# A change to a kernel

A Trainium2 kernel in raw Bass. Each change is traced through the code before it is run; then its result is given, and at the end why.

## The inputs

The reference program's inputs, by name, type and shape:

~~~text
x: float32 [625, 256]
src: int32 [10000]
dst: int32 [10000]
edge_type_16: int32 [10000]
edge_weight: float32 [10000]
edge_weight1: float32 [10000, 1]
node_vec: float32 [625]
L0_gnn_W0: float32 [512, 256]
L0_gnn_b0: float32 [256]
L0_gnn_W1: float32 [512, 256]
L0_gnn_b1: float32 [256]
L0_gnn_W2: float32 [512, 256]
L0_gnn_b2: float32 [256]
L0_gnn_Wf: float32 [1024, 256]
L0_gnn_bf: float32 [256]
L1_gnn_weight: float32 [16, 256, 256]
L1_gnn_gate_weight: float32 [16, 256, 1]
L2_gnn_Wp: float32 [128, 256]
L2_gnn_bp: float32 [128]
L2_gnn_W1: float32 [256, 128]
L2_gnn_b1: float32 [256]
L2_gnn_W2: float32 [256, 128]
L2_gnn_b2: float32 [256]
L3_gnn_gat_w: float32 [256, 256]
L3_gnn_gat_a_src: float32 [4, 64]
L3_gnn_gat_a_tgt: float32 [4, 64]
L3_gnn_gat_b: float32 [256]
L3_gnn_ln_local_g: float32 [256]
L3_gnn_ln_local_b: float32 [256]
L3_gnn_ln_global_g: float32 [256]
L3_gnn_ln_global_b: float32 [256]
L3_gnn_ln2_g: float32 [256]
L3_gnn_ln2_b: float32 [256]
L3_gnn_in_proj_w: float32 [512, 256]
L3_gnn_conv_w: float32 [256, 4]
L3_gnn_conv_b: float32 [256]
L3_gnn_x_proj_w: float32 [48, 256]
L3_gnn_dt_proj_w: float32 [256, 16]
L3_gnn_dt_proj_b: float32 [256]
L3_gnn_A_log: float32 [256, 16]
L3_gnn_D_param: float32 [256]
L3_gnn_out_proj_w: float32 [256, 256]
L3_gnn_wl: float32 [256, 256]
L3_gnn_wg: float32 [256, 256]
L3_gnn_ff1_w: float32 [512, 256]
L3_gnn_ff1_b: float32 [512]
L3_gnn_ff2_w: float32 [256, 512]
L3_gnn_ff2_b: float32 [256]
~~~

## The kernel

This version passes the check below. Parts that the changes do not touch are left out, as marked.

~~~python
from contextlib import ExitStack
import numpy as np
import concourse.bass as bass
from concourse import mybir
ALU = mybir.AluOpType
ACT = mybir.ActivationFunctionType
F32 = mybir.dt.float32
F16 = mybir.dt.float16
BF16 = mybir.dt.bfloat16
I32 = mybir.dt.int32
AX_X = mybir.AxisListType.X
ds = bass.ds
N = 625
T = 125
NT = N // T
NP = N + 1
E = 10000
ET = E // T
D = 256
C = D // 128
R = 16
Q = 128
NH, FH = 4, 64
NS = 16
RK = 16
DB = RK + 2 * NS
K4 = 4
EPS = 1e-5
BANK = 512
FAR = -1.0e30
PC = {}
at = 0
for name, n in [("b0", 2), ("b1", 2), ("b2", 2), ("bp", 1), ("conv_w", 8), ("conv_b", 2), ("dt_b", 2),
                ("A_log", 32), ("D", 2), ("ff1_b", 4)]:
    PC[name] = at
    at += n
PCOLS = at
ROW = {name: i for i, name in enumerate(["bf", "b1", "b2", "gat_b", "lnl_g", "lnl_b", "lng_g", "lng_b", "ln2_g",
                                         "ln2_b", "ff2_b", "a_src", "a_tgt"])}
NROW = len(ROW)
A1_WORDS = 19656
BANKED = ((0, 2), (2, 4), (4, NT))
W0SCALE = 16.0
HALVES = ((0, 0), (0, 1), (1, 0))
WSCALE = 256.0
GT = 4
GROUPS = ET // GT
LOW = NT // 2
UN = 4
MT = 5
MGROUPS = ET // MT
MRING = 4 * MT
RING = 2 * GT
ARING = 4 * GT
EARLY = 3
X_ROWS = list(range(RK)) * 2 + list(range(RK, DB)) * 3
W3 = {}
at = 0
for name, n in [("gat", C * D), ("in", C * 2 * D), ("out", C * D), ("wl", C * D), ("wg", C * D),
                ("ff1", C * 2 * D), ("ff2", 2 * C * D)]:
    W3[name] = at
    at += n
W3COLS = at
def pieces(lo, hi):
    out = []
    while lo < hi:
        end = min(hi, (lo // BANK + 1) * BANK)
        out.append((lo, end))
        lo = end
    return out
def gnn_kernel(nc, x_in, edge_int, edge_flt, noise, pcols_in, rows_in, w0_in, w1_in, gw_in, w2_in, w3_in, xw_in, dtw_in,
               out, table):
    ctx = ExitStack()
    with ctx:
        def sb(name, shape, dt=F32):
            return ctx.enter_context(nc.sbuf_tensor(name, shape, dt))
        sems = {}
        def S(name):
            if name not in sems:
                sems[name] = ctx.enter_context(nc.semaphore(name))
            return sems[name]
        ident = sb("ident", [128, 128])
        ones = sb("ones", [128, 1], F16)
        iota = sb("iota", [128, NP], F16)
        pcol = sb("pcol", [128, 1])
        ncol = sb("ncol", [128, NT])
        edgei = sb("edgei", [T, 3, ET], I32)
        edgef = sb("edgef", [T, 3, ET])
        edgew = sb("edgew", [T, 2, ET])
        idx = sb("idx", [T, ET], I32)
        x = sb("x", [T, NT, D])
        CT = sb("CT", [T, NT, N])
# ... lines 93 to 111 left out
        pick = sb("pick", [128, 2 * NS], BF16)
        span = sb("span", [ET, 2])
        spans = sb("spans", [1, 3, GROUPS])
        reached = sb("reached", [1, GROUPS, NT + 2], I32)
        A0 = sb("A0", [128, ET * NP // 2])
        A1 = sb("A1", [128, A1_WORDS + NT * D])
        hn = A1[0:T, A1_WORDS:A1_WORDS + NT * D].rearrange("p (s n) -> p s n", s=NT)
        spans_m = A1[0:1, 19584:19584 + 3 * MGROUPS].rearrange("p (k g) -> p k g", k=3)
        reached_m = A1[0:1, 3072:3072 + MGROUPS * (NT + 2)].bitcast(I32).rearrange("p (g k) -> p g k", g=MGROUPS)
        PS = ctx.enter_context(nc.psum_tensor("PS", [128, 8 * BANK], F32))
        def a0(lo, n, rows_=128):
            return A0[0:rows_, lo:lo + n]
        def a1(lo, n, rows_=128):
            return A1[0:rows_, lo:lo + n]
        def cut(ap, k):
            return ap.rearrange("p (k n) -> p k n", k=k)
        ohd = A0[0:T, :].bitcast(F16)
        w_first, w_last = a1(10120, 3072), a1(13980, 2048)
        w_first16 = A1[:, 0:3072].bitcast(F16).rearrange("p (l k n) -> p l k n", l=3, k=2)
# ... lines 131 to 134 left out
               for l in range(4)]
        g = A1[0:T, 10120:11400].bitcast(F16).rearrange("p (k s n) -> p k s n", k=2, s=NT)
        ohs = [A1[0:T, at_ + NP // 2 * j:at_ + NP // 2 * (j + 1)].bitcast(F16)
               for at_ in (17025, 6370) for j in range(ARING // 2)]
        tmp = cut(a1(11400, 1250), C)
        idxf = a1(13900, ET, T)
        rcB = a1(12650, N)
        zB = a1(13275, N)
        CTn = A1[0:T, 13900:17025].bitcast(F16).rearrange("p (k s n) -> p k s n", k=2, s=NT)
        CTn_parts = [((0, 2), cut(a1(17025, 1250, T), 2)), ((2, 4), cut(a1(18275, 1250, T), 2)),
                     ((4, 5), cut(a1(11400, 625, T), 1))]
        wring = a1(0, 2048).rearrange("p (j c n) -> p j c n", j=4, c=C)
        hT = cut(a1(2048, 1250), C)
        gate = a1(3298, NT * R, T).rearrange("p (s r) -> p s r", s=NT)
        ystage = a1(3378, 2 * NT * D, T).rearrange("p (j s n) -> p j s n", j=2, s=NT)
        w16 = [A1[:, 5938 + 512 * j:5938 + 512 * j + 512].bitcast(F16)
                      .rearrange("p (k c n) -> p k c n", k=2, c=C) for j in range(4)]
        hT16 = A1[:, 7986:7986 + 1250].bitcast(F16).rearrange("p (k c s n) -> p k c s n", k=2, c=C, s=NT)
        GR = 40
        GG = 5
        gath = [a1(D * j if j < 8 else 10880 + D * (j - 8), D, T) for j in range(GR)]
        def gath_of(i, j):
            return A1[0:T, ds(i * A1_WORDS + D * j, D)] if j < NT else gath[j]
        hilo = [A1[0:T, at_ + D * j:at_ + D * j + D].bitcast(F16).rearrange("p (k n) -> p k n", k=2)
                for at_, n in ((3378, 14), (2048, 4), (19072, 2)) for j in range(n)]
        gw = gw_sb[:, :].rearrange("p (c r) -> p c r", c=C)
        AwTf = a1(6962, NT * N, T)
        AwT = cut(AwTf, NT)
        wohs = [A1[0:T, at_ + NP * j:at_ + NP * j + NP].bitcast(F16).rearrange("p (k n) -> p k n", k=2)
                for at_ in (6962, 3378) for j in range(RING // 2)]
        wsplit = cut(a1(9500, 2 * ET, T), 2)
        wsplit16 = a1(9660, ET // 2, T).bitcast(F16)
        keyB = a1(3378, N, T)
        junk = a1(4003, N, T)
        low = a1(4628, N, T)
        rankB = a1(5253, N, T)
        w2 = a1(10087, 768)
        w3 = a1(10880, W3COLS)
        rows_late = a1(16000, (NROW - EARLY) * D).rearrange("p (r n) -> p r n", n=D)
        qT = a1(0, N)
        hpT = a1(625, N)
        hpn = a1(1250, NT * Q, T).rearrange("p (s n) -> p s n", s=NT)
        aggT = a1(625, N)
        P = a0(0, 12500, T).rearrange("p (s h n) -> p s h n", s=NT, h=NH)
        V = a0(12500, 5000, T).rearrange("p (j h n) -> p j h n", j=2, h=NH)
        stgt = a0(17500, 2500, T).rearrange("p (h n) -> p h n", h=NH)
        far = cut(a0(20000, NT * N, T), NT)
        trow = a0(23125, N, NH)
        wprod = cut(a1(5938, C * D), C)
        projn = a1(0, NT * NH * 65, T).rearrange("p (s h f) -> p s h f", s=NT, h=NH)
        hl = cut(a1(3378, NT * D, T), NT)
        sa = cut(a1(5938, NT * D, T), NT)
        sb_ = hl
        ha = cut(a1(8498, NT * D, T), NT)
        ssrc = small[:, 0:20].rearrange("p (s h) -> p s h", s=NT)
        m1 = small[:, 25:26]
        gm = small[:, 26:27]
        minus_gm = small[:, 27:28]
        den = small[:, 30:50].rearrange("p (s h) -> p s h", s=NT)
        den_flat = small[:, 30:50]
        mx = den
        PT = A1[0:T, 7218:7218 + 1563].bitcast(F16)[:, 0:NT * N].rearrange("p (s n) -> p s n", s=NT)
# ... lines 197 to 222 left out
        def row(name):
            i = ROW[name]
            src = rows_early[:, i:i + 1, :] if i < EARLY else rows_late[:, i - EARLY:i - EARLY + 1, :]
            return src[0:T].to_broadcast([T, NT, D])
        def pc(name, c=0):
            return pcols[:, PC[name] + c:PC[name] + c + 1]
        def W(name, n):
            return w3[:, W3[name]:W3[name] + n]
        def nat(b, s):
            return PS[0:T, b * BANK + s * D:b * BANK + s * D + D]
        def nat_all(b):
            return PS[0:T, b * BANK:b * BANK + NT * D].rearrange("p (s n) -> p s n", s=NT)
        def adjacency(lo, hi):
            return PS[0:T, 128 * lo:128 * hi].rearrange("p (b n) -> p b n", n=128)[:, :, 0:T]
        def squares(flat, lo, hi):
            return flat[:, T * lo:T * hi].rearrange("p (b n) -> p b n", n=T)
        def tr(b, c, rows_=128):
            return PS[0:rows_, (b + 2 * c) * BANK:(b + 2 * c) * BANK + N]
        EXP_ORDER = (1, 0, 2, 3, 4)
        POOL_TILES, DVE_TILES, P_ORDER = (0, 3), (1, 2, 4), (1, 0, 2, 3, 4)
# ... lines 243 to 245 left out
        def _(sp):
# ... lines 247 to 260 left out
            def store_rows(r, j):
                sp.wait_ge(S("y_act"), r + 1)
                sp.wait_ge(S("y_dve"), r + 1)
                sp.dma_start(table[ds(r, 1)].rearrange("r (p s) n -> p (r s) n", s=NT),
                             ystage[:, j % 2]).then_inc(S(f"y_stored{j % 2}"), 16)
            with sp.Fori(0, R // 4 - 1) as i:
                for j in range(4):
                    sp.wait_ge(S("wlow_ready"), i * 4 + j + 1)
                    sp.dma_start(wring[:, j], w1_in[:, ds(i * 4 + j + 4, 1)].rearrange("p r c n -> p (r c) n")
                                 ).then_inc(S(f"wr_in{j}"), 16)
                    store_rows(i * 4 + j, j)
            for j in range(4):
                store_rows(R - 4 + j, j)
            for j in range(2):
                sp.wait_ge(S(f"y_stored{j}"), 16 * R // 2)
            sp.sem_inc(S("table_ready"), 1)
            sp.wait_ge(S("lo_ready"), ET)
            sp.dma_start(w3, w3_in).then_inc(S("w3_in"), 16)
            sp.dma_start(rows_late, rows_in[EARLY:NROW].partition_broadcast(128)).then_inc(S("rows_late_in"), 16)
            sp.wait_ge(S("hn_ready"), 3)
            sp.dma_start(xw, xw_in).then_inc(S("xw_in"), 16)
            sp.wait_ge(S("out_ready"), 1)
            sp.dma_start(out.rearrange("(s p) f -> p s f", p=T), x[:, :, :]).then_inc(S("out_done"), 16)
            sp.wait_ge(S("out_done"), 16)
        @block.gpsimd
        def _(pool):
            pool.iota(iota[:, :], pattern=[[1, NP]], base=0, channel_multiplier=0,
                      allow_small_or_imprecise_dtypes=True).then_inc(S("iota_ready"), 1)
            pool.iota(pcol[:, :], pattern=[[1, 1]], base=0, channel_multiplier=1,
                      allow_small_or_imprecise_dtypes=True).then_inc(S("iota_ready"), 1)
            pool.iota(ncol[:, :], pattern=[[T, NT]], base=0, channel_multiplier=1,
                      allow_small_or_imprecise_dtypes=True).then_inc(S("iota_ready"), 1)
            pool.memset(zero[:, :], 0.0).then_inc(S("constants_ready"), 1)
            pool.memset(ones[:, :], 1.0).then_inc(S("constants_ready"), 1)
            pool.wait_ge(S("w0_in"), 32)
            for l in range(3):
                wl = cut(w_first[:, 1024 * l:1024 * l + 1024], 2)
                pool.tensor_tensor(wl[:, 0], wl[:, 0], wl[:, 1], ALU.subtract).then_inc(S("wd_ready"), 1)
            pool.wait_ge(S("w0_high"), 2)
            pool.tensor_tensor(w_first16[:, :, 1], cut(w_first, 3), w_first16[:, :, 0], ALU.subtract
                               ).then_inc(S("w0_low"), 1)
            pool.tensor_tensor(w_last16[:, 1], w_last, w_last16[:, 0], ALU.subtract).then_inc(S("w0_low"), 1)
            pool.wait_ge(S("idx_ready"), 1)
            pool.wait_ge(S("table_ready"), 1)
            for t in range(ET):
                if t == GR:
                    pool.wait_ge(S("gathered0"), 16 * GG)
                if t >= GR + NT:
                    pool.wait_ge(S("lo_ready"), t - GR + 1)
                pool.indirect_dma_start(gath_of(t // GR, t % GR), None, table.rearrange("r n f -> (r n) f"),
                                        bass.IndirectOffsetOnAxis(idx[:, t:t + 1], 0)
                                        ).then_inc(S(f"gathered{t % GR // GG}"), 16)
            for s in POOL_TILES:
                pool.wait_ge(S("e_exp"), EXP_ORDER.index(s) + 1)
                pool.tensor_tensor(P[:, s], P[:, s], CT[:, s:s + 1].to_broadcast([T, NH, N]), ALU.mult
                                   ).then_inc(S("p_pool"), 1)
            for n in range(NS):
                for c in range(C):
                    k = C * n + c
                    pool.wait_ge(S("scanned"), k + 1)
                    pool.wait_ge(S("C_ready"), n + 1)
                    if k >= 2:
                        pool.wait_ge(S("y_added"), k - 1)
                    pool.tensor_tensor(hc[:, c], hss[n % 2][:, c], Cs[:, n % 2], ALU.mult).then_inc(S("hc_ready"), 1)
            pool.wait_ge(S("att_used"), 1)
            pool.tensor_tensor(sa, sa, hn[:, :, :], ALU.add).then_inc(S("sa_sum"), 1)
            pool.wait_ge(S("rows_late_in"), 16)
            pool.wait_ge(S("sa_sum"), 1)
            pool.tensor_tensor(sa, sa, row("gat_b"), ALU.add).then_inc(S("sa_sum"), 1)
        @block.scalar
        def _(act):
            count = [0]
            def link(ins):
                count[0] += 1
                ins.then_inc(S("act_chain"), 1)
                act.wait_ge(S("act_chain"), count[0])
            def norm_sqrt(k):
                act.wait_ge(S("var_ready"), k)
                act.activation(sd[:, :], ve[:, :], ACT.Sqrt).then_inc(S("std_ready"), 1)
# ... lines 340 to 361 left out
            def relu_transposed(k, dst):
                act.wait_ge(S("tr_done"), k)
                for c in range(C):
                    act.activation(dst[:, c], PS[:, 2 * c * BANK:2 * c * BANK + 640]
                                   .rearrange("p (s n) -> p s n", s=NT)[:, :, 0:T], ACT.Relu
                                   ).then_inc(S("hT_ready"), 1)
# ... lines 368 to 375 left out
            def high_weights(i, j):
                act.wait_ge(S(f"wr_in{j % 4}"), 16 * (i + j // 4 + 1))
                act.activation(w16[j % 4][:, 0], wring[:, j % 4], ACT.Copy, scale=WSCALE
                               ).then_inc(S("whigh_ready"), 1)
            def two_rows(i, j):
                act.wait_ge(S("y_mm"), i * 4 + j + 1)
                if j >= 2 or not isinstance(i, int) or i:
                    act.wait_ge(S(f"y_stored{j % 2}"), 16 * (i * 2 + j // 2))
                for s in range(2):
                    last = act.activation(ystage[:, j % 2, s], nat(3 * (j % 2), s), ACT.Copy,
                                          scale=gate[:, s, ds(i * 4 + j, 1)])
                last.then_inc(S("y_act"), 1)
            high_weights(0, 0)
            high_weights(0, 1)
            with act.Fori(0, R // 4 - 1) as i:
                for j in range(4):
                    high_weights(i, j + 2)
# ... lines 393 to 399 left out
            act.wait_ge(S("edgew_in"), 16)
            with act.Fori(0, ET // GR) as i:
                for j in range(GR):
                    t = i * GR + j
                    if j % GG == 0:
                        act.wait_ge(S(f"gathered{j // GG}"), 16 * GG * (i + 1))
                    act.wait_ge(S("split_free"), t + 1)
                    act.activation(hilo[j % MRING][:, 0], gath_of(i, j), ACT.Copy, scale=edgew[:, 1, ds(t, 1)]
                                   ).then_inc(S("hi_ready"), 1)
            act.wait_ge(S("keyB_mm"), 1)
# ... lines 410 to 432 left out
            def add_source(s):
                if s >= 2:
                    act.wait_ge(S("leaky_done"), s - 1)
                for h in range(NH):
                    last = act.activation(V[:, s % 2, h], stgt[:, h], ACT.Identity, bias=ssrc[:, s, h:h + 1])
                last.then_inc(S("v_ready"), 1)
# ... lines 439 to 457 left out
            def exponentials(s):
                act.wait_ge(S("leaky_done"), s + 1)
                if s in POOL_TILES:
                    link(act.activation(P[:, s], P[:, s], ACT.Relu, scale=-1.0, bias=gm))
                    act.activation(P[:, s], P[:, s], ACT.Exp, scale=-1.0).then_inc(S("e_exp"), 1)
                else:
                    act.activation(P[:, s], P[:, s], ACT.Exp, bias=minus_gm).then_inc(S("e_exp"), 1)
# ... lines 465 to 518 left out
        def _(pe):
            mm = pe.matmul
            def transposes(src, k):
                for c in range(C):
                    for s in range(NT):
                        last = pe.transpose(PS[:, 2 * c * BANK + 128 * s:2 * c * BANK + 128 * s + T],
                                            src[:, s, 128 * c:128 * c + 128], ident[0:T, 0:T])
                last.then_inc(S("tr_done"), 1)
            def rows_product(bank, lT, r, first, banks_done=None):
                for lo, hi in BANKED:
                    for s in range(lo, hi):
                        last = mm(nat(bank, s), lT[:, s * T:s * T + T], r, start=first and s == lo, stop=False,
                                  skip_group_check=True)
                    if banks_done:
                        last.then_inc(S(banks_done), 1)
                return last
            def wide(out_at, rows_, ops):
                for lo, hi in pieces(out_at, out_at + N):
                    for i, (l, r) in enumerate(ops):
                        last = mm(PS[0:rows_, lo:hi], l, r[:, lo - out_at:hi - out_at],
                                  start=i == 0, stop=i == len(ops) - 1)
                return last
            pe.wait_ge(S("ident_ready"), 1)
            pe.wait_ge(S("edgef_ready"), 1)
            pe.transpose(PS[0:ET, 7 * BANK:7 * BANK + T], edgef[:, 1], ident[0:T, 0:T]).then_inc(S("targets_mm"), 1)
            pe.wait_ge(S("hn_ready"), 1)
            transposes(hn, 1)
            pe.wait_ge(S("hlow_ready"), 2)
            pe.wait_ge(S("span_ready"), 1)
            for k in range(2):
                last = pe.transpose(PS[0:1, 7 * BANK + 128 * k:7 * BANK + 128 * k + ET], span[:, k:k + 1],
                                    ident[0:ET, 0:ET])
            last.then_inc(S("spans_mm"), 1)
            pe.wait_ge(S("reached_ready"), 1)
            reached_regs = [pe.alloc_register(f"reached{d}") for d in range(UN * (NT + 2))]
            def for_reached(table_, i, u, add):
                if u == 0:
                    pe.load(reached_regs, table_[0:1, ds(i * UN, UN)])
                reached_reg = reached_regs[(NT + 2) * u:]
                for half_, tiles in enumerate((range(LOW), range(LOW, NT))):
                    with pe.If_ne(reached_reg[NT + half_], 0):
                        for d in tiles:
                            with pe.If_ne(reached_reg[d], 0):
                                add(d)
            def clear(banks):
                for b in banks:
                    mm(PS[:, b * BANK:(b + 1) * BANK], zero[0:T, :], iota[0:T, 0:BANK], start=True, stop=False,
                       skip_group_check=True)
            def close(at_):
                return mm(PS[:, at_:at_ + 16], zero[0:T, :], iota[0:T, 0:16], start=False, stop=False,
                          skip_group_check=True)
            def add_edges(i, u, sources, counted=False):
                def add(d):
                    for j in range(GT):
                        onehot = ohd[:, ds(i * (UN * GT * NP) + ((GT * u + j) * NP + d * T), T)]
                        for s in range(NT):
                            at_ = d * 128 + s * 640
                            for src_ in sources[j]:
                                mm(PS[0:T, at_:at_ + T], src_[:, s * T:s * T + T], onehot, start=False,
                                   stop=False, skip_group_check=True)
                        if counted:
                            at_ = (NT * NT + d) * 128
                            mm(PS[:, at_:at_ + T], ones[0:T, :].to_broadcast([T, 128]), onehot,
                               start=False, stop=False, skip_group_check=True)
                for_reached(reached, i, u, add)
            pe.wait_ge(S("constants_ready"), 2)
            clear(range(8))
            pe.sem_inc(S("ohs_used"), ARING)
            with pe.Fori(0, GROUPS // UN) as i:
                for u in range(UN):
                    pe.wait_ge(S("onehots"), 2 * GT * (i * UN + u + 1))
                    add_edges(i, u, [[ohs[(GT * u + j) % ARING]] for j in range(GT)], True)
                    close(0).then_inc(S("ohs_used"), GT)
            close(0).then_inc(S("adjacency_done"), 1)
            pe.wait_ge(S("w0_low"), 2)
            pe.wait_ge(S("CT_act"), 1)
            for l in range(3):
                h, w = hTs[l], wl0[l]
                for c in range(C):
                    if l:
                        pe.wait_ge(S("hlow_ready"), C * l + c + 1)
                    for a, b in HALVES:
                        last = rows_product(0, h[:, a, c], w[:, b, 2 + c], c + a + b == 0)
                last.then_inc(S("g_mm"), 1)
                if l == 0:
                    pe.wait_ge(S("CT_dve"), 1)
                    pe.wait_ge(S("cnt_used"), 1)
                def sums(m, ops, first):
                    at_ = (3 + 2 * m) * BANK
                    for lo, hi in pieces(at_, at_ + N):
                        for i, (l_, r) in enumerate(ops):
                            last = mm(PS[:, lo:hi], l_, r[:, lo - at_:hi - at_], start=first and i == 0, stop=False,
                                      skip_group_check=True)
                    return last
# ... lines 613 to 617 left out
                for m in range(C):
                    sums(m, [(g[:, a, s, 128 * m:128 * m + 128], CTn[:, b, s]) for s in range(NT) for a, b in HALVES],
                         False).then_inc(S("pre_mm"), 1)
            for k in range(4 * C):
                if k >= 3 * C:
# ... lines 623 to 628 left out
            pe.wait_ge(S("hT_ready"), 10)
            pe.wait_ge(S("params_in"), 64)
            def spread(c, s):
                return hT[:, c].rearrange("p (n s) -> p s n", s=NT)[:, s]
            for s in range(NT):
                for c in range(C):
                    last = mm(PS[0:T, 6 * BANK + s * R:6 * BANK + s * R + R], spread(c, s), gw[:, c],
                              start=c == 0, stop=c == C - 1)
            last.then_inc(S("gate_mm"), 1)
            pe.wait_ge(S("hT16_ready"), 1)
            def relation(i, j, first):
                pe.wait_ge(S("wlow_ready"), i * 4 + j + 1)
                if not first:
                    pe.wait_ge(S("y_act"), i * 4 + j - 1)
                    pe.wait_ge(S("y_dve"), i * 4 + j - 1)
                for s in range(NT):
                    for c in range(C):
                        for k, (a, b) in enumerate(HALVES):
                            last = mm(nat(3 * (j % 2), s), hT16[:, a, c, s], w16[j][:, b, c],
                                      start=c + k == 0, stop=c + k == C + 1)
                last.then_inc(S("y_mm"), 1)
            for j in range(4):
                relation(0, j, j < 2)
            with pe.Fori(1, R // 4) as i:
                for j in range(4):
                    relation(i, j, False)
            pe.wait_ge(S("y_act"), R)
            pe.wait_ge(S("y_dve"), R)
            clear(range(7))
            pe.sem_inc(S("wohs_used"), RING)
            with pe.Fori(0, GROUPS // UN) as i:
                for u in range(UN):
                    pe.wait_ge(S("wonehots"), GT * (i * UN + u + 1))
                    add_edges(i, u, [[wohs[(GT * u + j) % RING][:, k] for k in range(2)] for j in range(GT)])
                    close(0).then_inc(S("wohs_used"), GT)
            close(0).then_inc(S("adjacency_done"), 1)
            pe.wait_ge(S("AwT_act"), 1)
            pe.wait_ge(S("AwT_dve"), 1)
            clear(range(3))
            pe.wait_ge(S("reached_ready"), 2)
            pe.sem_inc(S("split_free"), MRING)
            with pe.Fori(0, MGROUPS // UN) as i:
                for u in range(UN):
                    pe.wait_ge(S("hi_ready"), MT * (i * UN + u + 1))
                    pe.wait_ge(S("lo_ready"), MT * (i * UN + u + 1))
                    def add(d):
                        for j in range(MT * u, MT * (u + 1)):
                            for k in range(2):
                                mm(PS[0:T, d * D:d * D + D], ohd[:, ds(i * (UN * MT * NP) + (j * NP + d * T), T)],
                                   hilo[j % MRING][:, k], start=False, stop=False, skip_group_check=True)
                    for_reached(reached_m, i, u, add)
                    close(0).then_inc(S("split_free"), MT)
            def along_columns(col):
                for s in range(NT):
                    last = pe.transpose(PS[0:T, 3 * BANK + s * 128:3 * BANK + s * 128 + T],
                                        col[:, s:s + 1].to_broadcast([T, T]), ident[0:T, 0:T])
                last.then_inc(S("keyB_mm"), 1)
            along_columns(key)
            pe.wait_ge(S("keyB_ready"), 1)
            pe.wait_ge(S("hn_ready"), 3)
            transposes(hn, 3)
            pe.wait_ge(S("hT_ready"), 12)
            pe.wait_ge(S("w2_in"), 16)
            wide(0, 128, [(w2[:, 128 * c:128 * c + 128], hT[:, c]) for c in range(C)]).then_inc(S("q_mm"), 1)
            pe.wait_ge(S("qT_ready"), 1)
# ... lines 694 to 703 left out
            pe.wait_ge(S("aggT_ready"), 1)
            rows_product(5, aggT, w2[:, 512:768], False).then_inc(S("l2_mm"), 1)
            pe.wait_ge(S("w3_in"), 16)
            pe.wait_ge(S("rankB_ready"), 1)
# ... lines 708 to 712 left out
            for s in range(NT):
                for c in range(C):
                    last = mm(PS[0:T, 5 * BANK + s * NH:5 * BANK + s * NH + NH], hT[:, c, s * T:s * T + T],
                              wst[:, 0, c], start=s + c == 0, stop=False, skip_group_check=True)
            last.then_inc(S("ssrc_mm"), 1)
            pe.wait_ge(S("trow_ready"), 1)
# ... lines 719 to 775 left out
            def add_states(n):
                for c in range(C):
                    pe.wait_ge(S("hc_ready"), C * n + c + 1)
                    for lo, hi in pieces(0, N):
                        last = mm(tr(4, c)[:, lo:hi], ident[:, :], hc[:, c, lo:hi],
                                  start=n == 0, stop=n == NS - 1, skip_group_check=True)
                    last.then_inc(S("y_added"), 1)
# ... lines 783 to 816 left out
            for c in range(C):
                rows_product(4, haT[:, c], wg[:, c], False, "g2_mm" if c == C - 1 else None)
            for k, (lo, hi) in enumerate(BANKED):
                pe.wait_ge(S("hf_ready"), k + 1)
# ... lines 821 to 828 left out
            for m in range(2 * C + 1):
# ... lines 830 to 834 left out
                if m:
                    pe.wait_ge(S("f1_ready"), m)
                    rows_product(4, f1T[:, m - 1], w2_[:, m - 1], m == 1, "ff2_mm" if m == 2 * C else None)
        @block.vector
        def _(dve):
            count = [0]
            def link(ins):
                count[0] += 1
                ins.then_inc(S("dve_chain"), 1)
                dve.wait_ge(S("dve_chain"), count[0])
            def norm(src, dst, k, g=None, b=None, middle=None, make=None):
                for k_, (lo, hi) in enumerate(BANKED):
                    if make:
# ... lines 848 to 853 left out
                link(last)
                dve.tensor_scalar(ve[:, :], mv[:, :, 1], EPS, None, ALU.add).then_inc(S("var_ready"), 1)
                dve.wait_ge(S("std_ready"), k)
                link(dve.reciprocal(rstd[:, :], sd[:, :]))
# ... lines 858 to 861 left out
                for s in range(NT):
                    if g is None:
                        last = dve.tensor_scalar(dst[:, s], src[:, s], mv[:, s, 0:1], rstd[:, s:s + 1],
                                                 ALU.subtract, ALU.mult)
                    else:
                        last = dve.scalar_tensor_tensor(middle[:, s], src[:, s], mv[:, s, 0:1], g[:, s],
                                                        ALU.subtract, ALU.mult)
                if g is not None:
                    link(last)
                    for s in range(NT):
# ... lines 872 to 874 left out
            dve.wait_ge(S("iota_ready"), 3)
            dve.tensor_scalar(ident[:, :], iota[:, 0:128], pcol[:, 0:1], None, ALU.is_equal
                              ).then_inc(S("ident_ready"), 1)
            dve.wait_ge(S("ident_ready"), 1)
# ... lines 879 to 883 left out
            dve.wait_ge(S("targets_mm"), 1)
            dve.tensor_reduce(span[:, 0:1], PS[0:ET, 7 * BANK:7 * BANK + T], AX_X, ALU.min)
            dve.tensor_reduce(span[:, 1:2], PS[0:ET, 7 * BANK:7 * BANK + T], AX_X, ALU.max
                              ).then_inc(S("span_ready"), 1)
            dve.wait_ge(S("x_in"), 16)
# ... lines 889 to 896 left out
            for k, op in enumerate((ALU.min, ALU.max)):
                at_ = 7 * BANK + 128 * k
                dve.tensor_reduce(spans_m[:, k], PS[0:1, at_:at_ + ET].rearrange("p (g j) -> p g j", j=MT), AX_X, op)
                link(dve.tensor_reduce(spans[:, k], PS[0:1, at_:at_ + ET].rearrange("p (g j) -> p g j", j=GT),
                                       AX_X, op))
            def reach(spans_, table_):
                for k, (first, end) in enumerate([(d, d + 1) for d in range(NT)] + [(0, LOW), (LOW, NT)]):
                    link(dve.tensor_scalar(spans_[:, 2], spans_[:, 0], float(T * end), None, ALU.is_lt))
                    link(dve.scalar_tensor_tensor(table_[:, :, k], spans_[:, 1], float(T * first), spans_[:, 2],
                                                  ALU.is_ge, ALU.mult))
            reach(spans, reached)
            dve.sem_inc(S("reached_ready"), 1)
            link(dve.tensor_scalar(idxf, edgef[:, 2], float(N), None, ALU.mult))
            link(dve.tensor_tensor(idxf, idxf, edgef[:, 0], ALU.add))
            dve.tensor_copy(idx[:, :], idxf).then_inc(S("idx_ready"), 1)
            with dve.Fori(0, ET // ARING) as i:
                for j in range(ARING):
                    t = i * ARING + j
                    dve.tensor_scalar(ohd[:, ds(t * NP, NP)], iota[0:T, :], edgef[:, 1, ds(t, 1)], None, ALU.is_equal
                                      ).then_inc(S("onehots"), 1)
                    dve.wait_ge(S("ohs_used"), t + 1)
                    dve.tensor_scalar(ohs[j], iota[0:T, :], edgef[:, 0, ds(t, 1)], None, ALU.is_equal
                                      ).then_inc(S("onehots"), 1)
            dve.wait_ge(S("adjacency_done"), 1)
            dve.wait_ge(S("w0_low"), 2)
            cnt = PS[:, NT * NT * 128:(NT * NT + NT) * 128].rearrange("p (d n) -> p d n", d=NT)[:, :, 0:T]
            link(dve.tensor_scalar(cut(rcB, NT), cnt, 1.0, None, ALU.max))
            dve.tensor_scalar(cut(zB, NT), cnt, 1.0, 1 / W0SCALE, ALU.min, ALU.mult).then_inc(S("cnt_used"), 1)
            link(dve.reciprocal(rcB, rcB))
# ... lines 926 to 931 left out
            for l in range(3):
                dve.wait_ge(S("g_ready"), l + 1)
                dve.tensor_tensor(g[:, 1], nat_all(0), g[:, 0], ALU.subtract).then_inc(S("glow_ready"), 1)
                if l == 0:
# ... lines 936 to 944 left out
                    dve.wait_ge(S("params_in"), 64)
                    link(dve.tensor_scalar(pcols[:, 0:3 * C], pcols[:, 0:3 * C], W0SCALE, None, ALU.mult))
                for c in range(C):
                    dve.wait_ge(S("pre_mm"), C * l + c + 1)
# ... lines 949 to 960 left out
            def low_weights(i, j):
                dve.wait_ge(S("whigh_ready"), i * 4 + j + 1)
                dve.scalar_tensor_tensor(w16[j % 4][:, 1], wring[:, j % 4], WSCALE, w16[j % 4][:, 0],
                                         ALU.mult, ALU.subtract).then_inc(S("wlow_ready"), 1)
            def three_rows(i, j):
                dve.wait_ge(S("y_mm"), i * 4 + j + 1)
                if j >= 2 or not isinstance(i, int) or i:
                    dve.wait_ge(S(f"y_stored{j % 2}"), 16 * (i * 2 + j // 2))
                dve.tensor_tensor(ystage[:, j % 2, 2:5], nat_all(3 * (j % 2))[:, 2:5],
                                  gate[:, 2:5, ds(i * 4 + j, 1)].to_broadcast([T, 3, D]), ALU.mult
                                  ).then_inc(S("y_dve"), 1)
            low_weights(0, 0)
            low_weights(0, 1)
            dve.wait_ge(S("gate_ready"), 1)
            reach(spans_m, reached_m)
            dve.sem_inc(S("reached_ready"), 1)
            dve.wait_ge(S("edgew_in"), 16)
            link(dve.tensor_copy(wsplit16, edgew[:, 0]))
            link(dve.tensor_copy(wsplit[:, 0], wsplit16))
            link(dve.tensor_tensor(wsplit[:, 1], edgew[:, 0], wsplit[:, 0], ALU.subtract))
            dve.wait_ge(S("gate_ready"), 2)
            with dve.Fori(0, R // 4 - 1) as i:
                for j in range(4):
                    low_weights(i, j + 2)
                    three_rows(i, j)
            for j in range(4):
                if j < 2:
                    low_weights(R // 4 - 1, j + 2)
                three_rows(R // 4 - 1, j)
            with dve.Fori(0, ET // RING) as i:
                for j in range(RING):
                    t = i * RING + j
                    dve.wait_ge(S("wohs_used"), t + 1)
                    if j == RING // 2:
                        dve.wait_ge(S("y_stored0"), 16 * R // 2)
                        dve.wait_ge(S("y_stored1"), 16 * R // 2)
                    for k in range(2):
                        last = dve.tensor_scalar(wohs[j][:, k], iota[0:T, :], edgef[:, 0, ds(t, 1)],
                                                 wsplit[:, k, ds(t, 1)], ALU.is_equal, ALU.mult)
                    last.then_inc(S("wonehots"), 1)
            dve.wait_ge(S("adjacency_done"), 2)
            dve.tensor_copy(squares(AwTf, 12, 25), adjacency(12, 25)).then_inc(S("AwT_dve"), 1)
            with dve.Fori(0, ET // GR) as i:
                for j in range(GR):
                    t = i * GR + j
                    dve.wait_ge(S("hi_ready"), t + 1)
                    dve.scalar_tensor_tensor(hilo[j % MRING][:, 1], gath_of(i, j), edgew[:, 1, ds(t, 1)],
                                             hilo[j % MRING][:, 0], ALU.mult, ALU.subtract).then_inc(S("lo_ready"), 1)
            dve.wait_ge(S("split_free"), MRING + ET)
            link(dve.scalar_tensor_tensor(x[:, :, :], nat_all(0), 0.0, x[:, :, :], ALU.max, ALU.add))
            norm(x, hn, 3).then_inc(S("hn_ready"), 1)
            dve.wait_ge(S("keyB_ready"), 1)
            for s in range(NT):
                link(dve.tensor_scalar(low, iota[0:T, 0:N], ncol[0:T, s:s + 1], None, ALU.is_lt))
                link(dve.tensor_scalar(junk, keyB, key[:, s:s + 1], None, ALU.is_lt, ALU.add,
                                       accum_out=rank[:, s:s + 1]))
                link(dve.scalar_tensor_tensor(junk, keyB, key[:, s:s + 1], low, ALU.is_equal, ALU.mult,
                                              accum_out=rank2[:, s:s + 1]))
            dve.tensor_tensor(rank[:, :], rank[:, :], rank2[:, :], ALU.add).then_inc(S("rank_ready"), 1)
            link(dve.tensor_tensor(x[:, :, :], x[:, :, :], row("b1"), ALU.add))
            link(dve.tensor_tensor(x[:, :, :], x[:, :, :], row("b2"), ALU.add))
            dve.wait_ge(S("w3_in"), 16)
            dve.wait_ge(S("rows_late_in"), 16)
            for k, name in enumerate(("a_src", "a_tgt")):
                i = ROW[name] - EARLY
                link(dve.tensor_tensor(wprod, W("gat", C * D).rearrange("p (c n) -> p c n", c=C),
                                       rows_late[:, i:i + 1, :].to_broadcast([128, C, D]), ALU.mult))
                link(dve.tensor_reduce(wst[:, k], wprod.rearrange("p c (h f) -> p c h f", h=NH), AX_X, ALU.add))
            dve.sem_inc(S("wst_ready"), 1)
            link(dve.tensor_scalar(far, CT[:, :, :], 0.0, FAR, ALU.is_equal, ALU.mult))
            dve.wait_ge(S("rank_ready"), 1)
            dve.wait_ge(S("agg2_mm"), 1)
            for s in range(NT):
                dve.tensor_scalar(PT[:, s], iota[0:T, 0:N], rank[:, s:s + 1], None, ALU.is_equal)
            dve.wait_ge(S("l2_mm"), 1)
            link(dve.tensor_tensor(x[:, :, :], x[:, :, :], nat_all(5), ALU.add))
            link(norm(x, hn, 4))
            dve.tensor_scalar(hn[:, :, :], hn[:, :, :], 0.0, None, ALU.max).then_inc(S("hn_ready"), 1)
            dve.memset(projn[:, :, :, FH:FH + 1], 1.0)
            dve.wait_ge(S("hn_ready"), 4)
# ... lines 1041 to 1047 left out
            def convolve():
                for c in range(C):
                    dve.wait_ge(S("xcp_ready"), c + 1)
                    link(dve.tensor_scalar(xc[:, c], xcp[:, c, 0:N], pc("conv_w", K4 * c), None, ALU.mult))
                    for k in range(1, K4):
                        last = dve.scalar_tensor_tensor(xc[:, c], xcp[:, c, k:k + N], pc("conv_w", K4 * c + k),
                                                        xc[:, c], ALU.mult, ALU.add)
                        if k < K4 - 1:
                            link(last)
                    last.then_inc(S("conv_done"), 1)
# ... lines 1058 to 1067 left out
            def leaky(s):
                dve.wait_ge(S("v_ready"), s + 1)
                dve.scalar_tensor_tensor(P[:, s], V[:, s % 2], 0.2, V[:, s % 2], ALU.mult, ALU.max
                                         ).then_inc(S("leaky_done"), 1)
# ... lines 1072 to 1077 left out
            link(dve.scalar_tensor_tensor(gm, gm, 0.2, gm, ALU.mult, ALU.max))
            dve.tensor_scalar(minus_gm, gm, -1.0, None, ALU.mult).then_inc(S("gm_ready"), 1)
            leaky(3)
            leaky(4)
            def times_edges(s):
                dve.wait_ge(S("e_exp"), EXP_ORDER.index(s) + 1)
                dve.scalar_tensor_tensor(P[:, s], P[:, s], 1.0, CT[:, s:s + 1].to_broadcast([T, NH, N]),
                                         ALU.min, ALU.mult).then_inc(S("p_dve"), 1)
# ... lines 1086 to 1093 left out
            for c in range(C):
                last = dve.tensor_scalar(dtx[:, c], PS[:, 5 * BANK + N * c:5 * BANK + N * c + N], pc("dt_b", c), None,
                                         ALU.add)
            last.then_inc(S("dt_read"), 1)
            dve.wait_ge(S("A_exp"), 1)
            dve.tensor_scalar(Aneg[:, :, :], Aneg[:, :, :], -1.0, None, ALU.mult).then_inc(S("A_ready"), 1)
            dve.wait_ge(S("dt_read"), 1)
            dve.scalar_tensor_tensor(dBx, dtx, -1.0, dtx, ALU.mult, ALU.max).then_inc(S("sp_abs"), 1)
            link(dve.tensor_scalar(dt, dtx, 0.0, None, ALU.max))
            times_edges(DVE_TILES[1])
            times_edges(DVE_TILES[2])
            dve.wait_ge(S("sp_exp"), 1)
            dve.tensor_scalar(hc, hs, 1.0, None, ALU.add).then_inc(S("sp_w"), 1)
            dve.wait_ge(S("sp_w"), 1)
            link(dve.scalar_tensor_tensor(dBx, hc, -1.0, hs, ALU.add, ALU.subtract))
# ... lines 1109 to 1116 left out
            att = PS[0:T, 0:NT * BANK].rearrange("p (s n) -> p s n", s=NT)[:, :, 0:NH * 65] \
                .rearrange("p s (h f) -> p s h f", h=NH)
            link(dve.tensor_scalar(den, att[:, :, :, FH], 1e-16, None, ALU.add))
            link(dve.reciprocal(den, den))
            for s in range(NT):
# ... lines 1122 to 1126 left out
            def inputs(n, c):
                dve.wait_ge(S("B_mm"), n + 1)
                if n >= 2:
                    dve.wait_ge(S("scanned"), C * (n - 2) + c + 1)
                dve.tensor_tensor(dBxs[n % 2][:, c], dtx[:, c], tr(0, 0), ALU.mult).then_inc(S("B_used"), 1)
# ... lines 1132 to 1146 left out
            for s in range(NT):
                last = dve.tensor_scalar(PTt[:, s], rankB, ncol[0:T, s:s + 1], None, ALU.is_equal)
            last.then_inc(S("PTt_ready"), 1)
            for c in range(C):
# ... lines 1151 to 1153 left out
            dve.wait_ge(S("sa_sum"), 2)
            dve.tensor_scalar(sb_, sa, 0.0, None, ALU.min).then_inc(S("elu_in"), 1)
            link(dve.tensor_scalar(sa, sa, 0.0, None, ALU.max))
            dve.wait_ge(S("elu_exp"), 1)
            link(dve.scalar_tensor_tensor(sa, sb_, -1.0, sa, ALU.add, ALU.add))
            norm(sa, hl, 5, row("lnl_g"), row("lnl_b"), hl).then_inc(S("hl_ready"), 1)
            def make_global(k, lo, hi):
                dve.wait_ge(S("back_mm"), k + 1)
                dve.tensor_tensor(sa[:, lo:hi], hn[:, lo:hi], nat_all(4)[:, lo:hi], ALU.add
                                  ).then_inc(S("back_used"), 1)
                dve.wait_ge(S("back_used"), k + 1)
# ... lines 1165 to 1174 left out
            def make_sum(k, lo, hi):
                dve.wait_ge(S("ff2_mm"), k + 1)
                link(dve.tensor_tensor(sa[:, lo:hi], sa[:, lo:hi], nat_all(4)[:, lo:hi], ALU.add))
            norm(sa, x, 7, row("ln2_g"), x, hl, make_sum).then_inc(S("out_ready"), 1)
def kernel(x, src, dst, edge_type_16, edge_weight, edge_weight1, node_vec, L1_gnn_weight, L1_gnn_gate_weight, **w):
    import concourse.bacc as bacc
    from concourse.bass_utils import run_bass_kernel_spmd
    f = {k: np.asarray(v) for k, v in w.items()}
    def edges(a):
        return np.asarray(a).reshape(ET, T).T
    def chunks(a):
        a = np.asarray(a)
        return a.reshape(-1, 128, a.shape[1]).transpose(1, 0, 2).reshape(128, -1)
    def vec(name):
        return f[name].reshape(-1, 128).T
# ... lines 1190 to 1211 left out
    }
    nc = bacc.Bacc("TRN2", target_bir_lowering=False, num_devices=1)
    args = [nc.dram_tensor("in_" + name, a.shape, mybir.dt.from_np(a.dtype), kind="ExternalInput").ap()
            for name, a in arrays.items()]
    out = nc.dram_tensor("out_x", (N, D), F32, kind="ExternalOutput").ap()
    table = nc.dram_tensor("table", (R, N, D), F32, kind="Internal").ap()
# ... lines 1218 to 1220 left out
~~~

## The check

Each version is built for the chip and then run in the instruction-level simulator with its race detector on. The run must end, and the outputs must be finite and agree with the reference within bounds. A version can fail by a data race, a semaphore race, a deadlock, NaN or inf, wrong values, a read of memory that it has not written, or a refusal by the build. The simulator fills memory that was never written with NaN and refuses most reads of bytes that still belong to an earlier tile.

## Change 1, to the kernel above

~~~diff
--- before.py
+++ after.py
@@ -50,8 +50,9 @@
 MT = 5
 MGROUPS = ET // MT
 MRING = 4 * MT
-RING = 2 * GT
 ARING = 4 * GT
+WUN = 3
+WRING = WUN * GT
 EARLY = 3
 X_ROWS = list(range(RK)) * 2 + list(range(RK, DB)) * 3
 W3 = {}
@@ -161,7 +162,7 @@
         AwTf = a1(6962, NT * N, T)
         AwT = cut(AwTf, NT)
         wohs = [A1[0:T, at_ + NP * j:at_ + NP * j + NP].bitcast(F16).rearrange("p (k n) -> p k n", k=2)
-                for at_ in (6962, 3378) for j in range(RING // 2)]
+                for at_, n in ((6962, 4), (5938, 1), (2048, 1), (A1_WORDS, 2), (3378, 4)) for j in range(n)]
         wsplit = cut(a1(9500, 2 * ET, T), 2)
         wsplit16 = a1(9660, ET // 2, T).bitcast(F16)
         keyB = a1(3378, N, T)
@@ -551,9 +552,10 @@
             last.then_inc(S("spans_mm"), 1)
             pe.wait_ge(S("reached_ready"), 1)
             reached_regs = [pe.alloc_register(f"reached{d}") for d in range(UN * (NT + 2))]
-            def for_reached(table_, i, u, add):
+            def for_reached(table_, i, u, add, un=UN, count=None):
                 if u == 0:
-                    pe.load(reached_regs, table_[0:1, ds(i * UN, UN)])
+                    count = count or un
+                    pe.load(reached_regs[0:count * (NT + 2)], table_[0:1, ds(i * un, count)])
                 reached_reg = reached_regs[(NT + 2) * u:]
                 for half_, tiles in enumerate((range(LOW), range(LOW, NT))):
                     with pe.If_ne(reached_reg[NT + half_], 0):
@@ -567,10 +569,10 @@
             def close(at_):
                 return mm(PS[:, at_:at_ + 16], zero[0:T, :], iota[0:T, 0:16], start=False, stop=False,
                           skip_group_check=True)
-            def add_edges(i, u, sources, counted=False):
+            def add_edges(i, u, sources, counted=False, un=UN, count=None):
                 def add(d):
                     for j in range(GT):
-                        onehot = ohd[:, ds(i * (UN * GT * NP) + ((GT * u + j) * NP + d * T), T)]
+                        onehot = ohd[:, ds(i * (un * GT * NP) + ((GT * u + j) * NP + d * T), T)]
                         for s in range(NT):
                             at_ = d * 128 + s * 640
                             for src_ in sources[j]:
@@ -580,7 +582,7 @@
                             at_ = (NT * NT + d) * 128
                             mm(PS[:, at_:at_ + T], ones[0:T, :].to_broadcast([T, 128]), onehot,
                                start=False, stop=False, skip_group_check=True)
-                for_reached(reached, i, u, add)
+                for_reached(reached, i, u, add, un, count)
             pe.wait_ge(S("constants_ready"), 2)
             clear(range(8))
             pe.sem_inc(S("ohs_used"), ARING)
@@ -655,12 +657,16 @@
             pe.wait_ge(S("y_act"), R)
             pe.wait_ge(S("y_dve"), R)
             clear(range(7))
-            pe.sem_inc(S("wohs_used"), RING)
-            with pe.Fori(0, GROUPS // UN) as i:
-                for u in range(UN):
-                    pe.wait_ge(S("wonehots"), GT * (i * UN + u + 1))
-                    add_edges(i, u, [[wohs[(GT * u + j) % RING][:, k] for k in range(2)] for j in range(GT)])
+            pe.sem_inc(S("wohs_used"), WRING)
+            def weighted_groups(i, count):
+                for u in range(count):
+                    pe.wait_ge(S("wonehots"), GT * (i * WUN + u + 1))
+                    add_edges(i, u, [[wohs[GT * u + j][:, k] for k in range(2)] for j in range(GT)], un=WUN,
+                              count=count)
                     close(0).then_inc(S("wohs_used"), GT)
+            with pe.Fori(0, GROUPS // WUN) as i:
+                weighted_groups(i, WUN)
+            weighted_groups(GROUPS // WUN, GROUPS % WUN)
             close(0).then_inc(S("adjacency_done"), 1)
             pe.wait_ge(S("AwT_act"), 1)
             pe.wait_ge(S("AwT_dve"), 1)
@@ -987,17 +993,20 @@
                 if j < 2:
                     low_weights(R // 4 - 1, j + 2)
                 three_rows(R // 4 - 1, j)
-            with dve.Fori(0, ET // RING) as i:
-                for j in range(RING):
-                    t = i * RING + j
+            def weighted_onehots(i, count):
+                for j in range(count):
+                    t = i * WRING + j
                     dve.wait_ge(S("wohs_used"), t + 1)
-                    if j == RING // 2:
+                    if j == WRING - 4:
                         dve.wait_ge(S("y_stored0"), 16 * R // 2)
                         dve.wait_ge(S("y_stored1"), 16 * R // 2)
                     for k in range(2):
                         last = dve.tensor_scalar(wohs[j][:, k], iota[0:T, :], edgef[:, 0, ds(t, 1)],
                                                  wsplit[:, k, ds(t, 1)], ALU.is_equal, ALU.mult)
                     last.then_inc(S("wonehots"), 1)
+            with dve.Fori(0, ET // WRING) as i:
+                weighted_onehots(i, WRING)
+            weighted_onehots(ET // WRING, ET % WRING)
             dve.wait_ge(S("adjacency_done"), 2)
             dve.tensor_copy(squares(AwTf, 12, 25), adjacency(12, 25)).then_inc(S("AwT_dve"), 1)
             with dve.Fori(0, ET // GR) as i:
~~~

### Trace

1. Hunks, in order.
 - Constants: `RING` (8) goes; `WUN = 3` and `WRING = 12` arrive.
 - `wohs`: 8 slots at 6962 and 3378 become 12 slots, 626 words each, with bases 6962 (4), 5938 (1), 2048 (1), `A1_WORDS` = 19656 (2), 3378 (4).
 - `for_reached`: `un` and `count` parameters; the register load takes `count * 7` registers.
 - `add_edges`: `un` scales the `ohd` offset and both parameters are passed on.
 - PE weighted loop: 20 // 3 = 6 trips plus a tail of 20 % 3 = 2 groups; `wohs_used` is seeded with 12.
 - DVE one-hot loop: 80 // 12 = 6 trips plus a tail of 8; the `y_stored` waits move from j = 4 to j = 8.

2. Slot spans in A1, in words. wohs[0..3]: 6962 to 9466. wohs[4]: 5938 to 6564. wohs[5]: 2048 to 2674. wohs[6]: 19656 to 20282. wohs[7]: 20282 to 20908. wohs[8..11]: 3378 to 5882. A1 has 19656 + 5*256 = 20936 words, so all are in bounds. The counts 4+1+1+2+4 give 12 = `WRING`. No total SBUF size changes.

3. Does the unrolling still cover every group? PE trip 0 waits `wonehots` for 4, 8, 12; trip 3 waits for 40, 44, 48; trip 5 waits for 64, 68, 72; the tail (i = 6, u = 0, 1) waits for 76 and 80. DVE increments once per t: trips 0 to 5 give 72, and the tail gives t = 72 to 79, reaching 80. The counts agree.

4. Does the ring deadlock or overwrite itself? Seed 12: DVE's t = 0..11 need `wohs_used` 1..12. Slot 0 again at t = 12 needs 13, which arrives as 16 with group 0's `close(0).then_inc(S("wohs_used"), GT)`. For t = 72, 73 is needed: 12 + 4*16 = 76 after group 15, which ends at t = 63; group 15 is u = 0 of trip 5, slots 0..3, so slot 0 (last used at t = 60) is free. The tail's t = 79 needs 80, which group 16 supplies. MATMULs complete in program order, so the increment on the close covers the group's reads. No cycle appears here.

5. Do the loads index correctly? In the loop, `reached_regs[0:21]` from `ds(i * 3, 3)`; the tail loads 14 registers from `ds(18, 2)`, groups 18 and 19. `reached` has 20 groups. `reached_regs[7 * u:]` stays within what was loaded. `ohd` tail offset: 6*3*4*626 + (4u+j)*626, one-hots 72 to 79. The two other callers leave `un` at 4 and `count` at None, so the load is still 28 registers.

6. wohs[0..3] and wohs[8..11] are the old places. The latter cover `ystage` (3378 to 5938). The waits `S("y_stored0")` and `S("y_stored1")` for 128 sit at j == 8, before the first write of slot 8. The last slot below it, 7, is not in `ystage`. That move is consistent. The tail never reaches j = 8, but trip 0 already waited.

7. wohs[4], 5938 to 6564, lies on w16[0] and w16[1] (5938 to 6962). Are weights still being read? DVE's t = 4 needs the PE seed, which follows `pe.wait_ge(S("y_act"), R)` and `pe.wait_ge(S("y_dve"), R)`; those follow the last `y_mm`, so every relation matmul is finished. The next tenant, `hilo` from 3378 to 6962, is written by ACT only after `split_free`, which PE seeds after the `AwT_act` and `AwT_dve` waits. Those stand after `adjacency_done`, so this slot closes.

8. wohs[5], 2048 to 2674, lies on `hT` (2048 to 3298). The gate matmuls read `hT`, and PE issues them before the relation matmuls, whose completion step 7 established. The readers that make `hT16` are in left-out lines; PE waits `hT16_ready` before the relations. The order of those readers cannot be shown further. `reached_m` is 3072 to 3184 and `wring` ends at 2048, so neither touches the slot. `hilo`'s four slots at 2048 are again behind `split_free`.

9. wohs[6..7] lie on 19656 to 20908. The declared view there is `hn` (19656 to 20936). Between the layer-two transposes and `norm(x, hn, 3)` hn itself has no printed reader. Is the area really idle, though? `gath_of` says otherwise: `A1[0:T, ds(i * A1_WORDS + D * j, D)] if j < NT`. With i = 1 and j = 0..4 the gather destinations are 19656 + 256*j, that is 19656 to 20936. GpSimd calls `gath_of(t // GR, t % GR)`, so t = 40 to 44 write exactly here.

10. When are these gathers issued? GpSimd waits `idx_ready`, `table_ready`, then at t = 40 `S("gathered0")` for 80, meaning gathers 0 to 4 have landed. The `lo_ready` wait is only for `t >= GR + NT`, which is 45. So t = 40..44 wait on nothing from `wohs_used`, `wonehots` or `adjacency_done`. `table_ready` comes from SP after `y_stored0` and `y_stored1` reach 128, which is about when the weighted phase begins.

11. Is there an order the other way? DVE writes wohs[6] at t = 6, 18, 30, 42, 54, 66, 78 and wohs[7] at t = 7, 19, ..., 79; its waits are `wohs_used` and, from j = 8, `y_stored`. None of them concerns `gathered0` for the second round. PE reads those slots behind `wonehots` alone. ACT's wait for 16*5*2 on `gathered0` comes in its second trip, after the whole weighted phase. Thus the DMA writes of gathers 40 to 44 and the DVE writes and PE reads of wohs[6..7] have no path between them in either direction.

12. Bytes for the first pair: gather 40 fills 19656 to 19912, on partitions 0 to 124; wohs[6][:, 0] starts at 19656 on the same 125 partitions. Gather 44 fills 20680 to 20936, overlapping wohs[7], which ends at 20908. A gather landing in the phase would spoil a weighted one-hot; a one-hot written after it would destroy a gathered row that ACT and DVE read later. The Trainium skill's page on DMA says that the ordering a kernel author has is the completion semaphore; here no engine of the weighted loop waits on it. Before the change `wohs` used only 6962 and 3378, outside all `gath` spans (0 to 2048, 10880 to 19072, 19656 to 20936).

13. Remaining operands: DVE writes fp16 into SBUF and PE reads fp16 from SBUF, as in the old slots; no PSUM bank changes. The int-valued `i` in the tails gives plain constant offsets.

14. Weighing: counts, registers, semaphore values and the slots at 5938 and 2048 trace clean on the printed lines. The slots at `A1_WORDS` share bytes with gathers 40 to 44, with no order either way, a fault of structure independent of timing. Wrong values could follow from it, but an ordering check should meet the unordered accesses first. The forecast is a data race in SBUF between the indirect DMA and the `wohs` writes or reads.

Verdict before the run: it fails with a data race (chance of passing: 4 in 100).

### Result

The version failed with a data race.

~~~text
RaceCondition: Single-core race (core 0)
WRITE(A1) without proper synchronization with prior op READ(A1) which is PE instruction #1812, but this WRITE is only synchronized with PE instructions through #1580. The current op is SDMA packets on SWDGE queue 0 (qPoolDynamic) engines 8,9,10,11,12 (#40 on engine 0).
Prior Instruction I-3924 :  PE Matmult out=[dt.float32@PS_set+128:[[4096, 125], [1, 125]]] in=[dt.float16@A0_set:R[PE_tmp_3922][[50080, 125], [1, 125]], dt.float16@A1_set+39312:[[41872, 125], [1, 125]]] start_tensor_calc=False stop_tensor_calc=False tile_size=(128, 128) tile_position=(0, 0) 
Current Instruction I-305 :  PL DMACopy out=[dt.float32@A1_set+19656:[[20936, 125], [1, 256]]] in=[dt.float32@table_set:[[256, 10000], [1, 256]], dt.int32@idx_set+40:[[80, 125], [1, 1]], R[Pool_last_index_303]] queue=qPoolDynamic mode=Copy oob_is_err=True cce_op=AluOpType.bypass single_packet=False ant_dge_precooked=False  update:S[gathered0]+=16
~~~

## Trying a fix

Steps 9 to 11 found it: DMACopy I-305, gather 40 (`idx_set+40`), writes A1 word 19656 while Matmult I-3924 reads fp16 39312, that word, as wohs[6]. Pool must wait for the weighted phase before gathers 40 to 44; one wait keeps all 12 slots.

~~~diff
--- before.py
+++ after.py
@@ -306,4 +306,5 @@
             for t in range(ET):
                 if t == GR:
+                    pool.wait_ge(S("adjacency_done"), 2)
                     pool.wait_ge(S("gathered0"), 16 * GG)
                 if t >= GR + NT:
~~~

The second `adjacency_done` increment follows every PE read of wohs, and those reads follow the DVE writes through `wonehots`, so gathers 40 to 44 come after both. The weighted phase needs nothing from these gathers, and gather 45 already waits on `lo_ready`, so no printed cycle arises. What remains is a left-out reader of `hT` or `hn` that the new slots at 2048 or 19656 might disturb; that seems unlikely. Chance of passing: 89 in 100.

The patched version passed the check.

The run confirms that the wait removes the reported race and deadlocks nothing; the patched version was not run on a chip. It cures the fault: group 19 still uses both shared slots, at t = 78 and 79, so a wait for the phase's end is no later than they need. It gives up any overlap of gathers 40 to 44 with that phase. A wait for `wohs_used` at 12 + 80 = 92 would serve too. Pool must wait for the phase only while the slots stay there.

## Why change 1 failed

The deciding rule is from the code and the message: when an engine and a DMA that another engine issues access the same bytes and at least one of them writes, a semaphore path must order the two, and here none does. Before the change no such path was needed, since `wohs` and the gather destinations shared no word. Results on a chip could go wrong too: the Trainium skill's overview calls unsynchronised access to the same memory a real hazard.

The trace in hindsight. The forecast was right. Step 9 decided it by laying `gath_of` over the new slots, and steps 10 and 11 showed that no wait joins the two sides. Step 12's first pair is the pair in the message.

Step 9's "Between the layer-two transposes and `norm(x, hn, 3)`" rests on left-out lines, since only `transposes(hn, 1)` and `transposes(hn, 3)` are printed; step 8 marks its own left-out readers.

The result settles the read of `wohs[6]` against gather 40. The pairs with `wohs[7]` and the DVE writes were not reported separately. The patched version keeps all 12 slots in their places, so its simulator pass supports steps 7 and 8 on the slots at 5938 and 2048, and the counts of steps 3 to 5.

To carry over. When a ring gains slots in words that look idle, lay every other view of those words over them, dynamic-offset DMA destinations included, and find what makes the ring's first write wait for the earlier users of those words, and what makes the next writer wait for the ring's last reader of exactly those slots, the tail trip counted.
